# Ordering of the expert accumulation on GpSimd in a fused differential-attention and MoE layer kernel

A Trainium2 kernel in raw Bass, reviewed for correctness before it was run.

## The reference

~~~python
import numpy as np
import jax
import jax.numpy as jnp
def _softmax(x, axis=-1):
    return jax.nn.softmax(x, axis=axis)
def _gelu(x):
    return jax.nn.gelu(x, approximate=True)
def _silu(x):
    return jax.nn.silu(x)
def _sigmoid(x):
    return jax.nn.sigmoid(x)
def _layernorm(x, axis=-1, eps=1e-05):
    m = jnp.mean(x, axis=axis, keepdims=True)
    v = jnp.var(x, axis=axis, keepdims=True)
    return (x - m) / jnp.sqrt(v + eps)
def _scatter_add(tgt, idx, src, axis=0):
    return tgt.at[idx].add(src)
def _segment_sum(src, seg, n):
    return jax.ops.segment_sum(src, seg, n)
kernel_name = 'mk_sandwich_d1_jaxref_r8_d1a82f'
def setup_inputs(seed: int=0):
    np.random.seed(seed)
    _w = jnp.asarray
    def _L0_attn_setup():
        import jax, jax.numpy as jnp
        import numpy as np
        D_MODEL = 128
        N_HEADS = 16
        HEAD_DIM = D_MODEL // N_HEADS
        SCALE = HEAD_DIM ** (-0.5)
        MIN_VAL = jnp.finfo(jnp.float32).min
        def _split_heads(y):
            B, T, _ = y.shape
            return y.reshape(B, T, N_HEADS, HEAD_DIM).transpose(0, 2, 1, 3)
        key = jax.random.key(seed)
        ks = jax.random.split(key, 7)
        B, T = (1, 256)
        s = D_MODEL ** (-0.5)
        return {'x': jax.random.normal(ks[0], (B, T, D_MODEL), dtype=jnp.float32), 'Wq': jax.random.normal(ks[1], (D_MODEL, D_MODEL), dtype=jnp.float32) * s, 'Wk1': jax.random.normal(ks[2], (D_MODEL, D_MODEL), dtype=jnp.float32) * s, 'Wk2': jax.random.normal(ks[3], (D_MODEL, D_MODEL), dtype=jnp.float32) * s, 'Wv': jax.random.normal(ks[4], (D_MODEL, D_MODEL), dtype=jnp.float32) * s, 'Wo': jax.random.normal(ks[5], (D_MODEL, D_MODEL), dtype=jnp.float32) * s, 'lambda_logit': jnp.zeros((N_HEADS,), dtype=jnp.float32)}
    _L0_attn_in = _L0_attn_setup()
    def _L0_ffn_setup():
        import jax, jax.numpy as jnp
        import numpy as np
        DIM = 128
        HIDDEN = 512
        E = 8
        K = 2
        def _ffn_hidden(h, multiple_of=32):
            h = int(2 * h / 3)
            return multiple_of * ((h + multiple_of - 1) // multiple_of)
        EXP_HID = _ffn_hidden(HIDDEN)
        SH_HID = _ffn_hidden(HIDDEN // 2)
        def _swiglu(t, a, b, c):
            return jax.nn.silu(t @ a) * (t @ c) @ b
        key = jax.random.key(seed)
        ks = jax.random.split(key, 8)
        def xavier(k, shape, fan_in, fan_out):
            lim = np.sqrt(6.0 / (fan_in + fan_out)).astype(np.float32)
            return jax.random.uniform(k, shape, jnp.float32, -lim, lim)
        return {'x': jax.random.normal(ks[0], (2, 256, DIM), jnp.float32), 'gate_w': xavier(ks[1], (E, DIM), DIM, E), 'w1': xavier(ks[2], (E, DIM, EXP_HID), DIM, EXP_HID), 'w2': xavier(ks[3], (E, EXP_HID, DIM), EXP_HID, DIM), 'w3': xavier(ks[4], (E, DIM, EXP_HID), DIM, EXP_HID), 'sw1': xavier(ks[5], (DIM, SH_HID), DIM, SH_HID), 'sw2': xavier(ks[6], (SH_HID, DIM), SH_HID, DIM), 'sw3': xavier(ks[7], (DIM, SH_HID), DIM, SH_HID)}
    _L0_ffn_in = _L0_ffn_setup()
    _d = {'L0_attn_x': _L0_attn_in['x'], 'L0_attn_Wq': _L0_attn_in['Wq'], 'L0_attn_Wk1': _L0_attn_in['Wk1'], 'L0_attn_Wk2': _L0_attn_in['Wk2'], 'L0_attn_Wv': _L0_attn_in['Wv'], 'L0_attn_Wo': _L0_attn_in['Wo'], 'L0_attn_lambda_logit': _L0_attn_in['lambda_logit'], 'L0_ffn_gate_w': _L0_ffn_in['gate_w'], 'L0_ffn_w1': _L0_ffn_in['w1'], 'L0_ffn_w2': _L0_ffn_in['w2'], 'L0_ffn_w3': _L0_ffn_in['w3'], 'L0_ffn_sw1': _L0_ffn_in['sw1'], 'L0_ffn_sw2': _L0_ffn_in['sw2'], 'L0_ffn_sw3': _L0_ffn_in['sw3']}
    _x0 = _d['L0_attn_x']
    _d['L0_attn_x'] = jax.random.normal(jax.random.fold_in(jax.random.key(seed), 1), (8, 512, 128), dtype=_x0.dtype)
    del _x0
    return _d
def reference(L0_attn_x, L0_attn_Wq, L0_attn_Wk1, L0_attn_Wk2, L0_attn_Wv, L0_attn_Wo, L0_attn_lambda_logit, L0_ffn_gate_w, L0_ffn_w1, L0_ffn_w2, L0_ffn_w3, L0_ffn_sw1, L0_ffn_sw2, L0_ffn_sw3):
    def _L0_attn_ref(x, Wq, Wk1, Wk2, Wv, Wo, lambda_logit):
        import jax, jax.numpy as jnp
        import numpy as np
        D_MODEL = 128
        N_HEADS = 16
        HEAD_DIM = D_MODEL // N_HEADS
        SCALE = HEAD_DIM ** (-0.5)
        MIN_VAL = jnp.finfo(jnp.float32).min
        def _split_heads(y):
            B, T, _ = y.shape
            return y.reshape(B, T, N_HEADS, HEAD_DIM).transpose(0, 2, 1, 3)
        B, T, _ = x.shape
        q = _split_heads(x @ Wq.T)
        k1 = _split_heads(x @ Wk1.T)
        k2 = _split_heads(x @ Wk2.T)
        v = _split_heads(x @ Wv.T)
        s1 = jnp.einsum('bhqd,bhkd->bhqk', q, k1) * SCALE
        s2 = jnp.einsum('bhqd,bhkd->bhqk', q, k2) * SCALE
        causal = jnp.arange(T)[None, :] <= jnp.arange(T)[:, None]
        s1 = jnp.where(causal[None, None], s1, MIN_VAL)
        s2 = jnp.where(causal[None, None], s2, MIN_VAL)
        attn_exp = jax.nn.softmax(s1, axis=-1)
        attn_noise = jax.nn.softmax(s2, axis=-1)
        lam = jax.nn.sigmoid(lambda_logit)[None, :, None, None]
        attn = attn_exp - lam * attn_noise
        denom = jnp.maximum(jnp.sum(jnp.abs(attn), axis=-1, keepdims=True), 1e-06)
        attn = attn / denom
        out = jnp.einsum('bhqk,bhkd->bhqd', attn, v)
        out = out.transpose(0, 2, 1, 3).reshape(B, T, D_MODEL)
        return out @ Wo.T
    def _L0_ffn_ref(x, gate_w, w1, w2, w3, sw1, sw2, sw3):
        import jax, jax.numpy as jnp
        import numpy as np
        DIM = 128
        HIDDEN = 512
        E = 8
        K = 2
        def _ffn_hidden(h, multiple_of=32):
            h = int(2 * h / 3)
            return multiple_of * ((h + multiple_of - 1) // multiple_of)
        EXP_HID = _ffn_hidden(HIDDEN)
        SH_HID = _ffn_hidden(HIDDEN // 2)
        def _swiglu(t, a, b, c):
            return jax.nn.silu(t @ a) * (t @ c) @ b
        B, S, D = x.shape
        xt = x.reshape(-1, D)
        T = xt.shape[0]
        logits = xt @ gate_w.T
        scores = jax.nn.softmax(logits, axis=-1)
        topk_w, topk_i = jax.lax.top_k(scores, K)
        comb = jnp.zeros((T, E), x.dtype).at[jnp.arange(T)[:, None], topk_i].add(topk_w)
        y = jnp.zeros_like(xt)
        for e in range(E):
            y = y + comb[:, e:e + 1] * _swiglu(xt, w1[e], w2[e], w3[e])
        y = y.reshape(B, S, D)
        return y + _swiglu(x, sw1, sw2, sw3)
    x = L0_attn_x
    x = x + _layernorm(_L0_attn_ref(_layernorm(x, axis=-1), L0_attn_Wq, L0_attn_Wk1, L0_attn_Wk2, L0_attn_Wv, L0_attn_Wo, L0_attn_lambda_logit), axis=-1)
    x = x + _layernorm(_L0_ffn_ref(_layernorm(x, axis=-1), L0_ffn_gate_w, L0_ffn_w1, L0_ffn_w2, L0_ffn_w3, L0_ffn_sw1, L0_ffn_sw2, L0_ffn_sw3), axis=-1)
    return x
_drawn_inputs = setup_inputs
def setup_inputs(seed=0):
    import zlib
    import numpy as np
    out = dict(_drawn_inputs(seed))
    spreads = {'L0_attn_lambda_logit': (0.0, 0.1)}
    factors = {}
    for name, (base, spread) in spreads.items():
        noise = np.random.default_rng([zlib.crc32(name.encode()), seed]).standard_normal(out[name].shape)
        drawn = base * np.exp(spread * noise) if base else spread * noise
        out[name] = jnp.asarray(drawn.astype(out[name].dtype))
    for name, factor in factors.items():
        out[name] = (out[name] * factor).astype(out[name].dtype)
    return out
~~~

## The kernel before

This version failed with a data race:

~~~text
RaceCondition: Single-core race (core 0)
READ(yacc) without proper synchronization with prior op WRITE(yacc) which is Pool instruction #783, but this READ is only synchronized with Pool instructions through #782.
Prior Instruction I-1164 :  PL TensorTensor wait:S[pool_chain]>=36 out=[dt.float32@yacc_set:[[512, 128], [1, 512]]] in=[dt.float32@yacc_set:[[512, 128], [1, 512]], dt.float32@yexp_set+512:[[1024, 128], [1, 512]]] op=AluOpType.add  update:S[acc_done]++1
Current Instruction I-1168 :  PL TensorTensor wait:S[pool_chain]>=37 out=[dt.float32@yacc_set:[[512, 128], [1, 512]]] in=[dt.float32@yacc_set:[[512, 128], [1, 512]], dt.float32@yexp_set:[[1024, 128], [1, 512]]] op=AluOpType.add  update:S[acc_done]++1
~~~

~~~python
import concourse.bass as bass
from concourse import mybir
from contextlib import ExitStack
def diff_attention_moe_layer(nc, x, Wq, Wk1, Wk2, Wv, Wo, lam, gate_w, w1, w2, w3, sw1, sw2, sw3, out):
    fp32, bf16 = mybir.dt.float32, mybir.dt.bfloat16
    ALU, ACT, AX = mybir.AluOpType, mybir.ActivationFunctionType, mybir.AxisListType
    B, T, D = x.shape
    P = 128
    H = lam.shape[0]
    HD = D // H
    NJ = T // P
    G = 4
    NG = H // G
    STEPS = NJ * NG
    SLOTS = STEPS * G
    E, _, HID = w1.shape
    SH = sw1.shape[1]
    SCALE = float(HD) ** -0.5
    EPS = 1e-5
    PARTS = 3
    KR = PARTS * PARTS * HD
    RING = 3
    groups = [[(0, P), (P, SH - P)]] + [[(0, P), (P, P), (2 * P, HID - 2 * P)] for _ in range(E)]
    items = [(e, c, rows) for e, ch in enumerate(groups) for c, (_, rows) in enumerate(ch)]
    NI = len(items)
    last_item = {e: k for k, (e, _, _) in enumerate(items)}
    NE = len(groups)
    FIRST_SLOT, LAST_SLOT = 16, 55
    weight = lambda s: s // (G * NG) + 1
    span = sum(weight(s) for s in range(FIRST_SLOT, LAST_SLOT))
    item_at, acc = {}, 0
    for s in range(FIRST_SLOT, LAST_SLOT + 1):
        k = len(item_at)
        if k < NI and acc * (NI - 1) >= k * span:
            item_at[s] = k
        acc += weight(s)
    assert len(item_at) == NI
    slot_of = {k: s for s, k in item_at.items()}
    gate_at = {slot_of[k] + 1: k for k in range(NI)}
    DOWN_LAG = 3
    down_at = {slot_of[last_item[e]] + DOWN_LAG: e for e in range(NE)}
    comb_at = {slot_of[last_item[e]] + DOWN_LAG + 1: e for e in range(NE)}
    V_SLOT = 7
    N1_SLOT, QK_SLOTS, SPLIT_SLOTS = 8, (9, 11, 13), (14, 19, 24)
    STATS_SLOT, APPLY_SLOT = 2, 5
    FINAL_STATS, FINAL_APPLY = 61, 63
    assert max(comb_at) < FINAL_STATS
    scratch = nc.dram_tensor("qk_parts", (3, PARTS, HD, H, T), bf16).ap()
    ctx = ExitStack()
    with ctx:
        def sb(name, shape, dt=fp32):
            return ctx.enter_context(nc.sbuf_tensor(name, shape, dt))
        def bank(name):
            return ctx.enter_context(nc.psum_tensor(name, [P, 512], fp32))
        def sem(name):
            return ctx.enter_context(nc.semaphore(name))
        stacks = [sb(n, [KR, H, T], bf16) for n in ("q_stack", "k1_stack", "k2_stack")]
        ex = sb("ex", [P, 2, 2, G, T])
        xb = sb("xb", [P, G, T])
        xT = sb("xT", [P, G, T])
        vpad = sb("vpad", [P, NJ, H, 32])
        w1s, w3s = sb("w1s", [P, NI, P]), sb("w3s", [P, NI, P])
        w2s = sb("w2s", [P, NI, P])
        gact = sb("gact", [P, 2, 3, T])
        th, prod = sb("th", [P, 2, T]), sb("prod", [P, 2, T])
        n2T_new, n2T = sb("n2T_new", [P, T]), sb("n2T", [P, T])
        x1_new, x1 = sb("x1_new", [P, NJ, D]), sb("x1", [P, NJ, D])
        yacc, yexp = sb("yacc", [P, NJ, D]), sb("yexp", [P, 2, NJ, D])
        xin, n1T, xres = sb("xin", [P, NJ, D]), sb("n1T", [P, T]), sb("xres", [P, NJ, D])
        qf = sb("qf", [P, 3, T])
        parts = sb("parts", [P, 3, PARTS, T], bf16)
        osb = sb("osb", [P, NG, P])
        on = sb("on", [P, H, HD])
        ao, n2, onT = (osb[:, i, :] for i in range(3))
        wT = sb("wT", [P, 5, P])
        gT = sb("gT", [P, E])
        ident = sb("ident", [P, P])
        identb, maskb = sb("identb", [P, P], bf16), sb("maskb", [P, P], bf16)
        maskf = sb("maskf", [P, P])
        nlam = sb("nlam", [P, H])
        nm = sb("nm", [P, 2, G, 2])
        Z = sb("Z", [P, 2, 2, G])
        rz, cz, nc_ = sb("rz", [P, G]), sb("cz", [P, G]), sb("negc", [P, G])
        zg, den, rden, sab = sb("zg", [P, 2, G]), sb("den", [P, H]), sb("rden", [P, H]), sb("sab", [P, G])
        half = sb("half", [P, 4])
        kinds = ("in", "att", "x1", "out")
        bst = {k: sb(f"bst_{k}", [P, NJ, 6]) for k in kinds}
        mv = {k: sb(f"mv_{k}", [P, NJ, 2]) for k in kinds}
        ve = {k: sb(f"ve_{k}", [P, NJ]) for k in kinds}
        rstd = {k: sb(f"rstd_{k}", [P, NJ]) for k in kinds}
        lg, sc, se = sb("lg", [P, NJ, E]), sb("sc", [P, NJ, E]), sb("se", [P, NJ])
        m8, lmx = sb("m8", [P, NJ, 8]), sb("lmx", [P, NJ])
        gtv, eqv, cum, comb = sb("gtv", [P, NJ, E]), sb("eqv", [P, NJ, E]), sb("cum", [P, NJ, E]), sb("comb", [P, NJ, E])
        cgt, keep = sb("cgt", [P, NJ]), sb("keep", [P, NJ, E])
        fence_cell, xres_cell = sb("fence_cell", [P, 1]), sb("xres_cell", [P, 1])
        wload = xT[:, 0:2, :].rearrange("p a b -> p (a b)")
        S = [bank(f"S{i}") for i in range(RING)]
        TB, OB, H1B, H3B, YB = bank("TB"), bank("OB"), bank("H1B"), bank("H3B"), bank("YB")
        names = """
        ld_w ld_ffn ld_x ld_xres ld_lam pool_consts lam_exp
        s_full s_free nm_ready last_exps x_ready t_full t_evac
        proj_full proj_evac o_full o_evac  y_full h1_full h3_full h1c_ready acc_done n2t_ready n2_ready
        st_in st_att st_x1 st_out rs_in rs_att rs_x1 rs_out n1_ready xin_free xres_free
        parts_ready parts_stored parts_free stack_in_use stack_free logits_ready gexp_ready
        out_ready out_stored dve_chain pool_chain pe_setup
        qf_mono p_mono y_mono g_mono""".split()
        q = {n: sem(n) for n in names}
        stack_loaded = [sem(f"stack_loaded{g}") for g in range(NG)]
        q.update({f"stack_loaded{g}": s for g, s in enumerate(stack_loaded)})
        class Tally:
            def __init__(self, eng, rings=()):
                self.eng, self.n = eng, {}
                for name, depth in rings:
                    self.n[name] = -depth
            def next(self, name, k=1):
                self.n[name] = self.n.get(name, 0) + k
                return self.n[name]
            def wait(self, name, k=1):
                v = self.next(name, k)
                if v > 0:
                    self.eng.wait_ge(q[name], v)
            def rebase(self):
                for name, v in self.n.items():
                    if v > 0:
                        self.eng.wait_ge(q[name], v)
                        self.eng.sem_inc(q[name], -v)
                    self.n[name] = min(v, 0)
        def p_base(b):
            return NI * (b - 1)
        Y_BODY = NE + 5 * NJ
        def y_base(b):
            return 0 if isinstance(b, int) and b == 0 else b * Y_BODY - (NE + 5 + 1)
        block = ctx.enter_context(nc.Block())
        def bodies(eng, f):
            f(0, True, False, True)
            with eng.Fori(1, B - 1) as b:
                f(b, True, True, True)
            f(B - 1, True, True, False)
            f(B, False, True, False)
        def fills(n):
            return [[0, 1]] if n // NG <= 1 else [[0], [1]]
        def x_buffer(m, attn):
            return xb if attn or m < STEPS - 1 else ex[:, m % 2, 0, :, :]
        def lagged(n, i, attn, prev):
            m, h = (n - 1, 0) if i == G - 1 else (n - 2, i + 1)
            return m % STEPS, h, attn if m >= 0 else prev
        def h_banks(k, attn):
            return (H1B, H3B) if attn or k % 2 == 0 else (S[0], S[1])
        def logits_here(n, i, attn, prev):
            return n % NG == 0 and i == 0 and (prev if n <= NG else attn)
        TAIL_FILLS = ((2, 0), (2, 1), (2, 2), (3, 3))
        FILLS = sum(G * len(fills(n)) for n in range(STEPS))
        assert FILLS % RING == 0
        first_fill = [sum(G * len(fills(m)) for m in range(n)) for n in range(STEPS)]
        @block.sync
        def _(sp):
            t = Tally(sp)
            def store_parts_and_stack(wait_free):
                for m in range(3):
                    t.wait("parts_ready")
                    for i in range(PARTS):
                        sp.dma_start(scratch[m, i].rearrange("d h t -> h d t"),
                                     parts[:, m, i, :]).then_inc(q["parts_stored"], 16)
                t.wait("parts_stored", 16 * 3 * PARTS)
                sp.sem_inc(q["parts_free"], 1)
                for g in range(NG):
                    if wait_free:
                        t.wait("stack_free")
                    hs = slice(G * g, G * (g + 1))
                    for i in range(PARTS):
                        for jj in range(PARTS):
                            r = (PARTS * i + jj) * HD
                            sp.dma_start(stacks[0][r:r + HD, hs, :],
                                         scratch[0, i, :, hs, :]).then_inc(stack_loaded[g], 16)
                        r = PARTS * i * HD
                        for m in (1, 2):
                            sp.dma_start(stacks[m][r:r + PARTS * HD, hs, :],
                                         scratch[m, :, :, hs, :].rearrange("i d h t -> (i d) h t")
                                         ).then_inc(stack_loaded[g], 16)
            def load_rows(dst, b):
                return sp.dma_start(dst[:, :, :], x[b].rearrange("(j p) d -> p j d", p=P)
                                    if isinstance(b, int) else
                                    x[bass.ds(b, 1)].rearrange("a (j p) d -> (a p) j d", p=P))
            load_rows(xin, 0).then_inc(q["ld_x"], 16)
            for i, w in enumerate((Wq, Wk1, Wk2, Wv, Wo)):
                sp.dma_start(wload[:, i * P:(i + 1) * P], w).then_inc(q["ld_w"], 16)
            sp.dma_start(wload[0:E, 5 * P:6 * P], gate_w).then_inc(q["ld_w"], 16)
            load_rows(xres, 0).then_inc(q["ld_xres"], 16)
            store_parts_and_stack(False)
            def body(b, attn, prev, nxt):
                if nxt:
                    t.wait("xin_free")
                    load_rows(xin, b + 1).then_inc(q["ld_x"], 16)
                if prev and attn:
                    t.wait("xres_free")
                    load_rows(xres, b).then_inc(q["ld_xres"], 16)
                if nxt:
                    t.wait("stack_in_use")
                    store_parts_and_stack(True)
                if prev:
                    t.wait("out_ready")
                    o = out[b - 1].rearrange("(j p) d -> p j d", p=P) if isinstance(b, int) else \
                        out[bass.ds(b - 1, 1)].rearrange("a (j p) d -> (a p) j d", p=P)
                    sp.dma_start(o, yacc[:, :, :]).then_inc(q["out_stored"], 16)
                t.rebase()
            t.rebase()
            bodies(sp, body)
        @block.gpsimd
        def _(pool):
            t = Tally(pool)
            gp = nc.gpsimd
            pool.sem_inc(q["out_stored"], 16)
            def chain(ins):
                ins.then_inc(q["pool_chain"], 1)
                t.wait("pool_chain")
            def wait_mono(name, value):
                pool.wait_ge(q[name], value)
                pool.sem_inc(q["pool_chain"], 1)
                t.wait("pool_chain")
            def inv_sqrt(kind, cols, done):
                t.wait("st_" + kind)
                chain(gp.tensor_scalar(ve[kind][:, cols], mv[kind][:, cols, 1], EPS, 0.0, ALU.add, ALU.add))
                n = cols.stop - cols.start
                gp.tensor_tensor(rstd[kind][:, cols], ve[kind][:, cols], half[:, 0:n], ALU.pow).then_inc(done, 1)
            gp.memset(half[:], -0.5)
            gp.memset(ident[:], 0.0)
            chain(gp.memset(maskf[:], 0.0))
            gp.affine_select(out=ident[:, :], in_=ident[:, :], compare_op=ALU.not_equal, fill=1.0, base=0,
                             pattern=[[-1, P]], channel_multiplier=1)
            gp.affine_select(out=maskf[:, :], in_=maskf[:, :], compare_op=ALU.is_ge, fill=-3.0e38, base=0,
                             pattern=[[-1, P]], channel_multiplier=1).then_inc(q["pool_consts"], 1)
            gp.memset(w1s[:], 0.0)
            chain(gp.memset(w3s[:], 0.0))
            for src, sh, dst in ((w1, sw1, w1s), (w3, sw3, w3s)):
                flat = dst[:, 2:, :].rearrange("p (e c) n -> p e (c n)", e=E)
                pool.dma_start(flat[:, :, 0:HID], src.rearrange("e d h -> d e h")).then_inc(q["ld_ffn"], 16)
                pool.dma_start(dst[:, 0:2, :].rearrange("p c n -> p (c n)")[:, 0:SH], sh).then_inc(q["ld_ffn"], 16)
            w2e = w2s[:, 2:, :].rearrange("p (e c) n -> p e c n", e=E)
            for e, ch in enumerate(groups):
                src = sw2 if e == 0 else w2[e - 1]
                for c, (h0, rows) in enumerate(ch):
                    dst = w2s[0:rows, c, :] if e == 0 else w2e[0:rows, e - 1, c, :]
                    pool.dma_start(dst, src[h0:h0 + rows, :]).then_inc(q["ld_ffn"], 16)
            inv_sqrt("in", slice(0, NJ), q["rs_in"])
            def split(b, m, free):
                if free:
                    t.wait("parts_free")
                wait_mono("qf_mono", 3 * b + (m + 1))
                chain(gp.tensor_scalar(parts[:, m, 0, :], qf[:, m, :], 1.0, 0.0, ALU.mult, ALU.add))
                chain(gp.tensor_tensor(qf[:, m, :], qf[:, m, :], parts[:, m, 0, :], ALU.subtract))
                chain(gp.tensor_scalar(parts[:, m, 1, :], qf[:, m, :], 1.0, 0.0, ALU.mult, ALU.add))
                gp.tensor_tensor(parts[:, m, 2, :], qf[:, m, :], parts[:, m, 1, :],
                                 ALU.subtract).then_inc(q["parts_ready"], 1)
            for m in range(3):
                split(0, m, False)
            t.rebase()
            def body(b, attn, prev, nxt):
                y, pb = y_base(b), p_base(b)
                for s in range(SLOTS):
                    n, i = s // G, s % G
                    tail = (attn or n < NG) and (prev or n >= NG)
                    if tail and n % NG == 2 and i == 3:
                        inv_sqrt("att", slice(0, 1), q["rs_att"])
                    if tail and n % NG == 3 and i == 1:
                        inv_sqrt("x1", slice(0, 1), q["rs_x1"])
                    if prev and s in gate_at:
                        k = gate_at[s]
                        e, c, rows = items[k]
                        pool.wait_ge(q["p_mono"], pb + (k + 1))
                        chain(gp.tensor_tensor(th[:, k % 2, :], th[:, k % 2, :], prod[:, k % 2, :], ALU.mult))
                        gp.tensor_tensor(gact[:, e % 2, c, :], th[:, k % 2, :], prod[:, k % 2, :],
                                         ALU.add).then_inc(q["g_mono"], 1)
                    if prev and s in comb_at:
                        e = comb_at[s]
                        wait_mono("y_mono", y + (y_index(attn, prev, e) + 1))
                        if e == 0:
                            t.wait("out_stored", 16)
                            gp.tensor_scalar(yacc[:, :, :], yexp[:, 0, :, :], 1.0, 0.0, ALU.mult,
                                             ALU.add).then_inc(q["acc_done"], 1)
                        else:
                            gp.tensor_tensor(yacc[:, :, :], yacc[:, :, :], yexp[:, e % 2, :, :],
                                             ALU.add).then_inc(q["acc_done"], 1)
                    if nxt and s == STATS_SLOT:
                        inv_sqrt("in", slice(0, NJ), q["rs_in"])
                    if nxt and s in SPLIT_SLOTS:
                        m = SPLIT_SLOTS.index(s)
                        split(b + 1, m, m == 0)
                    if prev and s == FINAL_STATS:
                        inv_sqrt("out", slice(0, NJ), q["rs_out"])
                t.rebase()
            def y_index(attn, prev, e):
                s_e = slot_of[last_item[e]] + DOWN_LAG
                count = e
                for s in range(s_e + 1):
                    n, i = s // G, s % G
                    tail = (attn or n < NG) and (prev or n >= NG)
                    count += (tail and (n % NG, i) in TAIL_FILLS) + logits_here(n, i, attn, prev)
                return count
            bodies(pool, body)
            pool.wait_ge(q["out_stored"], 16)
        @block.scalar
        def _(act):
            t = Tally(act)
            act.dma_start(nlam[:, :], lam.partition_broadcast(P)).then_inc(q["ld_lam"], 16)
            act.wait_ge(q["ld_lam"], 16)
            nc.scalar.activation(nlam[:, :], nlam[:, :], ACT.Exp, scale=-1.0).then_inc(q["lam_exp"], 1)
            act.wait_ge(q["pool_consts"], 1)
            nc.scalar.copy(identb[:, :], ident[:, :])
            nc.scalar.copy(maskb[:, :], maskf[:, :]).then_inc(q["pe_setup"], 1)
            def evac(dst, src):
                t.wait("t_full")
                return nc.scalar.copy(dst, src)
            evac(wT[:, 0:4, :].rearrange("p a b -> p (a b)"), TB[:, :]).then_inc(q["t_evac"], 1)
            t.wait("t_full")
            nc.scalar.copy(wT[:, 4, :], TB[:, 0:P])
            nc.scalar.copy(gT[:, :], TB[:, P:P + E]).then_inc(q["t_evac"], 1)
            def evac_proj(dst, src, done, scale=1.0):
                t.wait("proj_full")
                if scale == 1.0:
                    nc.scalar.copy(dst, src).then_inc(q[done], 1)
                else:
                    nc.scalar.mul(dst, src, scale).then_inc(q[done], 1)
            def evac_n1():
                evac_proj(n1T[:, :], H3B[:, :], "proj_evac")
            def evac_qk(m):
                evac_proj(qf[:, m, :], (H1B, H3B)[m % 2][:, :], "qf_mono", SCALE if m == 0 else 1.0)
            evac_n1()
            for m in range(3):
                evac_qk(m)
            t.rebase()
            def exps(n, i, last):
                par, N = n % 2, P * (n // NG + 1)
                f = first_fill[n] + i * len(fills(n))
                for mats in fills(n):
                    t.wait("nm_ready")
                    for c, m in enumerate(mats):
                        ins = nc.scalar.activation(ex[:, par, m, i, 0:N], S[f % RING][:, c * N:(c + 1) * N],
                                                   ACT.Exp, bias=nm[:, par, i, m:m + 1], scale=1.0,
                                                   accum_out=Z[:, par, m, i:i + 1])
                    ins.then_inc(q["last_exps"] if last and f >= FILLS - RING else q["s_free"], 1)
                    f += 1
            def evac_x(n, i):
                N = P * (n // NG + 1)
                evac(xT[:, i, 0:N], TB[:, 0:N]).then_inc(q["t_evac"], 1)
            def body(b, attn, prev, nxt):
                gb = p_base(b)
                for s in range(SLOTS):
                    n, i = s // G, s % G
                    if attn:
                        exps(n, i, not nxt)
                    haveC = attn if n >= 2 else prev
                    m, h, have = lagged(n, i, attn, prev)
                    if have:
                        evac_x(m, h)
                    if haveC and i == 3 and n % NG == 1:
                        t.wait("o_full")
                        nc.scalar.copy(osb[:, :, :].rearrange("p a b -> p (a b)"), OB[:, :]).then_inc(q["o_evac"], 1)
                    if attn and s == V_SLOT:
                        evac_proj(vpad[:, :, :, 0:HD].rearrange("p a b c -> p (a b) c"),
                                  H1B[:, :].rearrange("p (a c) -> p a c", c=HD), "proj_evac")
                    if nxt and s == N1_SLOT:
                        evac_n1()
                    if nxt and s in QK_SLOTS:
                        evac_qk(QK_SLOTS.index(s))
                    if prev and s in item_at:
                        k = item_at[s]
                        if k >= 2:
                            act.wait_ge(q["g_mono"], gb + (k - 1))
                        t.wait("h1_full")
                        h1_bank, _ = h_banks(k, attn)
                        nc.scalar.activation(th[:, k % 2, :], h1_bank[:, :], ACT.Tanh, scale=0.5)
                        nc.scalar.mul(prod[:, k % 2, :], h1_bank[:, :], 0.5).then_inc(q["h1c_ready"], 1)
                    if prev and s == NG * G + 1:
                        t.wait("logits_ready")
                        nc.scalar.activation(sc[:, :, :].rearrange("p a b -> p (a b)"),
                                             lg[:, :, :].rearrange("p a b -> p (a b)"),
                                             ACT.Exp).then_inc(q["gexp_ready"], 1)
                t.rebase()
            bodies(act, body)
        @block.vector
        def _(dve):
            t = Tally(dve)
            v = nc.vector
            def chain(ins):
                ins.then_inc(q["dve_chain"], 1)
                t.wait("dve_chain")
            def note(ins):
                ins.then_inc(q["dve_chain"], 1)
                return t.next("dve_chain")
            def after(mark):
                dve.wait_ge(q["dve_chain"], mark)
            def stats(kind, src, cols):
                for c, a in zip(cols, src):
                    m = note(v.bn_stats(bst[kind][:, c, :], a))
                after(m)
                for c in cols:
                    ins = v.bn_aggr(mv[kind][:, c, :], bst[kind][:, c, :])
                ins.then_inc(q["st_" + kind], 1)
            def normalise(dst, src, kind, c):
                return v.tensor_scalar(dst, src, mv[kind][:, c, 0:1], rstd[kind][:, c:c + 1],
                                       ALU.subtract, ALU.mult)
            v.memset(vpad[:], 0.0)
            chain(v.memset(keep[:], 1.0))
            chain(v.memset(keep[:, :, 0:1], 0.0))
            def fence():
                chain(v.memset(fence_cell[:, :], 0.0))
            def ln_in_stats():
                t.wait("ld_x", 16)
                stats("in", [xin[:, j, :] for j in range(NJ)], range(NJ))
            def ln_in_apply():
                t.wait("rs_in")
                for j in range(NJ):
                    ins = normalise(xin[:, j, :], xin[:, j, :], "in", j)
                ins.then_inc(q["n1_ready"], 1)
            ln_in_stats()
            ln_in_apply()
            dve.wait_ge(q["lam_exp"], 1)
            chain(v.tensor_scalar(nlam[:, :], nlam[:, :], 1.0, None, ALU.add))
            chain(v.reciprocal(nlam[:, :], nlam[:, :]))
            chain(v.tensor_scalar(nlam[:, :], nlam[:, :], -1.0, None, ALU.mult))
            t.rebase()
            def row_max(n, i):
                par, N = n % 2, P * (n // NG + 1)
                f = first_fill[n] + i * len(fills(n))
                for mats in fills(n):
                    t.wait("s_full")
                    v.tensor_reduce(nm[:, par, i, mats[0]:mats[-1] + 1],
                                    S[f % RING][:, 0:len(mats) * N].rearrange("p (m n) -> p m n", n=N),
                                    AX.X, ALU.max, negate=True).then_inc(q["nm_ready"], 1)
                    f += 1
            def coefs_and_abs_sums(n, haveB, haveC):
                m, par = (n - 1) % STEPS, (n - 1) % 2
                g = m % NG
                if haveB:
                    note(v.reciprocal(rz[:, :], Z[:, par, 1, :]))
                    note(v.tensor_scalar(zg[:, par, :], Z[:, par, 0, :], 1e-6, None, ALU.mult))
                    note(v.tensor_tensor(cz[:, :], nlam[:, G * g:G * g + G], Z[:, par, 0, :], ALU.mult))
                if haveC:
                    if not haveB:
                        note(v.memset(fence_cell[:, :], 0.0))
                    N = P * ((n - 2) % STEPS // NG + 1)
                    after(t.n["dve_chain"])
                    src = x_buffer((n - 2) % STEPS, haveB)
                    note(v.tensor_reduce(sab[:, :], src[:, :, 0:N], AX.X, ALU.add, apply_absolute_value=True))
                if haveB:
                    if not haveC:
                        after(t.n["dve_chain"])
                    mark = note(v.tensor_tensor(nc_[:, :], cz[:, :], rz[:, :], ALU.mult))
                    after(mark)
            def denominators(m):
                g = m % NG
                after(t.n["dve_chain"])
                note(v.tensor_tensor(den[:, G * g:G * g + G], sab[:, :], zg[:, m % 2, :], ALU.max))
            def combine(m, h, dst):
                par, N = m % 2, P * (m // NG + 1)
                v.scalar_tensor_tensor(out=dst[:, h, 0:N], in0=ex[:, par, 1, h, 0:N],
                                       scalar=nc_[:, h:h + 1], in1=ex[:, par, 0, h, 0:N],
                                       op0=ALU.mult, op1=ALU.add).then_inc(q["x_ready"], 1)
            def tail_slot(n, i):
                jt = (n // NG - 1) % NJ
                if n % NG == 2 and i == 0:
                    after(t.n["dve_chain"])
                    chain(v.reciprocal(rden[:, :], den[:, :]))
                    t.wait("y_full")
                    v.tensor_tensor(on[:, :, :], YB[:, :].rearrange("p (h d) -> p h d", d=32)[:, :, 0:HD],
                                    rden[:, :].unsqueeze(2).broadcast_to([P, H, HD]),
                                    ALU.mult).then_inc(q["y_mono"], 1)
                if n % NG == 2 and i == 1:
                    t.wait("y_full")
                    v.tensor_copy(onT[:, :], YB[:, 0:P]).then_inc(q["y_mono"], 1)
                if n % NG == 2 and i == 2:
                    t.wait("y_full")
                    v.tensor_copy(ao[:, :], YB[:, 0:D]).then_inc(q["y_mono"], 1)
                    fence()
                    stats("att", [ao[:, :]], [0])
                if n % NG == 3 and i == 0:
                    t.wait("rs_att")
                    chain(normalise(ao[:, :], ao[:, :], "att", 0))
                    if jt == 0:
                        t.wait("ld_xres", 16)
                    chain(v.tensor_tensor(x1_new[:, jt, :], ao[:, :], xres[:, jt, :], ALU.add))
                    stats("x1", [x1_new[:, jt, :]], [0])
                if n % NG == 3 and i == 2:
                    t.wait("rs_x1")
                    normalise(n2[:, :], x1_new[:, jt, :], "x1", 0).then_inc(q["n2_ready"], 1)
                    if jt == NJ - 1:
                        v.memset(xres_cell[:, :], 0.0).then_inc(q["xres_free"], 1)
                if n % NG == 3 and i == 3:
                    t.wait("y_full")
                    v.tensor_copy(n2T_new[:, jt * P:(jt + 1) * P], YB[:, 0:P]).then_inc(q["y_mono"], 1)
                    if jt == NJ - 1:
                        fence()
                        v.tensor_copy(n2T[:, :], n2T_new[:, :]).then_inc(q["n2t_ready"], 1)
                        v.tensor_copy(x1[:, :, :], x1_new[:, :, :])
            def read_logits(jt):
                t.wait("y_full")
                v.tensor_copy(lg[:, jt, :], YB[:, 0:E]).then_inc(q["y_mono"], 1)
            def router_exp():
                fence()
                chain(v.tensor_reduce(lmx[:, :], lg[:, :, :], AX.X, ALU.max))
                v.tensor_tensor(lg[:, :, :], lg[:, :, :], lmx[:, :].unsqueeze(2).broadcast_to([P, NJ, E]),
                                ALU.subtract).then_inc(q["logits_ready"], 1)
            def router_top2():
                t.wait("gexp_ready")
                chain(v.tensor_reduce(se[:, :], sc[:, :, :], AX.X, ALU.add))
                chain(v.reciprocal(se[:, :], se[:, :]))
                chain(v.tensor_tensor(sc[:, :, :], sc[:, :, :], se[:, :].unsqueeze(2).broadcast_to([P, NJ, E]), ALU.mult))
                for j in range(NJ):
                    m = note(v.max(m8[:, j, :], sc[:, j, :]))
                after(m)
                second = m8[:, :, 1:2].broadcast_to([P, NJ, E])
                v.tensor_tensor(gtv[:, :, :], sc[:, :, :], second, ALU.is_gt)
                v.tensor_tensor(cgt[:, :], m8[:, :, 0], m8[:, :, 1], ALU.is_gt)
                m = note(v.tensor_tensor(eqv[:, :, :], sc[:, :, :], second, ALU.is_equal))
                after(m)
                m = note(v.tensor_copy(comb[:, :, :], eqv[:, :, :]))
                after(m)
                chain(v.tensor_tensor(comb[:, :, 0], eqv[:, :, 0], cgt[:, :], ALU.add))
                flat = "p a b -> p (a b)"
                chain(v.tensor_tensor_scan(cum[:, :, :].rearrange(flat), keep[:, :, :].rearrange(flat),
                                           comb[:, :, :].rearrange(flat), 0.0, ALU.mult, ALU.add))
                chain(v.scalar_tensor_tensor(out=eqv[:, :, :].rearrange(flat), in0=cum[:, :, :].rearrange(flat),
                                             scalar=2.0, in1=eqv[:, :, :].rearrange(flat),
                                             op0=ALU.is_le, op1=ALU.mult))
                chain(v.tensor_tensor(gtv[:, :, :], gtv[:, :, :], eqv[:, :, :], ALU.add))
                chain(v.tensor_tensor(comb[:, :, :], gtv[:, :, :], sc[:, :, :], ALU.mult))
            def body(b, attn, prev, nxt):
                for s in range(SLOTS):
                    n, i = s // G, s % G
                    tail = (attn or n < NG) and (prev or n >= NG)
                    haveB, haveC = attn if n >= 1 else prev, attn if n >= 2 else prev
                    if attn:
                        row_max(n, i)
                    if i == 2:
                        if haveB and not attn:
                            t.wait("last_exps", RING)
                        coefs_and_abs_sums(n, haveB, haveC)
                    m, h, have = (n - 1, i - 2, haveB) if i >= 2 else (n - 2, i + 2, haveC)
                    if have:
                        combine(m % STEPS, h, x_buffer(m % STEPS, attn))
                    if haveC and i == 3:
                        denominators((n - 2) % STEPS)
                    if prev and s in comb_at:
                        e = comb_at[s]
                        t.wait("y_full")
                        if e >= 2:
                            dve.wait_ge(q["acc_done"], e - 1)
                        dst = yexp[:, e % 2, :, :]
                        src = YB[:, :].rearrange("p (j d) -> p j d", j=NJ)
                        if e == 0:
                            v.tensor_copy(dst, src).then_inc(q["y_mono"], 1)
                        else:
                            v.tensor_tensor(dst, src, comb[:, :, e - 1:e].broadcast_to([P, NJ, D]),
                                            ALU.mult).then_inc(q["y_mono"], 1)
                    if prev and s in gate_at:
                        k = gate_at[s]
                        t.wait("h1c_ready")
                        t.wait("h3_full")
                        v.tensor_tensor(prod[:, k % 2, :], prod[:, k % 2, :], h_banks(k, attn)[1][:, :],
                                        ALU.mult).then_inc(q["p_mono"], 1)
                    if tail:
                        tail_slot(n, i)
                    if logits_here(n, i, attn, prev):
                        read_logits((n // NG - 2) % NJ)
                    if prev and s == NG * G + 1:
                        router_exp()
                    if prev and s == NG * G + 3:
                        router_top2()
                    if nxt and s == STATS_SLOT:
                        ln_in_stats()
                    if nxt and s == APPLY_SLOT:
                        ln_in_apply()
                    if prev and s == FINAL_STATS:
                        dve.wait_ge(q["acc_done"], NE)
                        t.next("acc_done", NE)
                        stats("out", [yacc[:, j, :] for j in range(NJ)], range(NJ))
                    if prev and s == FINAL_APPLY:
                        t.wait("rs_out")
                        for j in range(NJ):
                            m = note(normalise(yacc[:, j, :], yacc[:, j, :], "out", j))
                        after(m)
                        v.tensor_tensor(yacc[:, :, :], yacc[:, :, :], x1[:, :, :],
                                        ALU.add).then_inc(q["out_ready"], 1)
                t.rebase()
            bodies(dve, body)
        @block.tensor
        def _(pe):
            t = Tally(pe, [("t_evac", 1), ("s_free", RING)])
            mm, tr = nc.tensor.matmul, nc.tensor.transpose
            def t_fill_wait():
                t.wait("t_evac")
            def t_fill_keep():
                pe.wait_ge(q["t_evac"], t.n["t_evac"] + 1)
            pe.wait_ge(q["ld_w"], 6 * 16)
            pe.wait_ge(q["pe_setup"], 1)
            t_fill_wait()
            for i in range(4):
                last = tr(TB[:, i * P:(i + 1) * P], wload[:, i * P:(i + 1) * P], ident[:, :])
            last.then_inc(q["t_full"], 1)
            t_fill_wait()
            tr(TB[:, 0:P], wload[:, 4 * P:5 * P], ident[:, :])
            tr(TB[:, P:P + E], wload[0:E, 5 * P:6 * P], ident[0:E, 0:E]).then_inc(q["t_full"], 1)
            def n1_transposes():
                t.wait("n1_ready")
                for j in range(NJ):
                    last = tr(H3B[:, j * P:(j + 1) * P], xin[:, j, :], ident[:, :])
                last.then_inc(q["proj_full"], 1)
            def project(m, b):
                bank, half_t = (H1B, H3B)[m % 2], T // 2
                if m == 2:
                    pe.wait_ge(q["qf_mono"], 3 * b + 1)
                first = mm(bank[:, 0:half_t], wT[:, m, :], n1T[:, 0:half_t], start=True, stop=True)
                if m == 0:
                    first.then_inc(q["xin_free"], 1)
                mm(bank[:, half_t:T], wT[:, m, :], n1T[:, half_t:T], start=True, stop=True).then_inc(q["proj_full"], 1)
            n1_transposes()
            t.wait("proj_evac")
            t_fill_keep()
            for m in range(3):
                project(m, 0)
            t.rebase()
            def scores(n, i, signal=None):
                j, h = n // NG, G * (n % NG) + i
                N = P * (j + 1)
                f = first_fill[n] + i * len(fills(n))
                for mats in fills(n):
                    t.wait("s_free")
                    for c, m in enumerate(mats):
                        first = mm(S[f % RING][:, c * N:(c + 1) * N], stacks[0][:, h, j * P:(j + 1) * P],
                                   stacks[1 + m][:, h, 0:N], start=True, stop=False)
                        if signal:
                            first.then_inc(q[signal], 1)
                            signal = None
                        last = mm(S[f % RING][:, (c + 1) * N - P:(c + 1) * N], identb[:, :], maskb[:, :],
                                  start=False, stop=True)
                    last.then_inc(q["s_full"], 1)
                    f += 1
            def transposes(m, h, src, signal=None):
                t.wait("x_ready")
                t_fill_wait()
                for c in range(m // NG + 1):
                    last = tr(TB[:, c * P:(c + 1) * P], src[:, h, c * P:(c + 1) * P], ident[:, :])
                    if signal and c == 0:
                        last.then_inc(q[signal], 1)
                last.then_inc(q["t_full"], 1)
            def values(n):
                j, g = n // NG, n % NG
                t_fill_keep()
                for c in range(j + 1):
                    for i in range(G):
                        last = mm(OB[32 * i:32 * i + 32, g * P:(g + 1) * P], vpad[:, c, G * g + i, :],
                                  xT[:, i, c * P:(c + 1) * P], start=(c == 0), stop=(c == j))
                if g == NG - 1:
                    last.then_inc(q["o_full"], 1)
            def body(b, attn, prev, nxt):
                pb, yb = p_base(b), y_base(b)
                yn = 0
                def y_wait():
                    nonlocal yn
                    first = isinstance(b, int) and b == 0 and yn == 0
                    if not first:
                        pe.wait_ge(q["y_mono"], yb + yn)
                    yn += 1
                for s in range(SLOTS):
                    n, i = s // G, s % G
                    tail = (attn or n < NG) and (prev or n >= NG)
                    haveC = attn if n >= 2 else prev
                    jt = (n // NG - 1) % NJ
                    if attn:
                        if n < NG and i == 0:
                            t.wait(f"stack_loaded{n}", 16 * PARTS * (PARTS + 2))
                        scores(n, i, "stack_in_use" if nxt and n == NG - 1 and i == 0 else None)
                    if tail and n % NG == 2 and i == 0:
                        y_wait()
                        t.wait("o_evac")
                        for g in range(NG):
                            last = tr(YB[:, g * P:(g + 1) * P], osb[:, g, :], ident[:, :])
                        last.then_inc(q["y_full"], 1)
                    if tail and n % NG == 2 and i == 1:
                        y_wait()
                        tr(YB[:, 0:P], on[:, :, :].rearrange("p h d -> p (h d)"), ident[:, :]).then_inc(q["y_full"], 1)
                    if tail and n % NG == 2 and i == 2:
                        y_wait()
                        mm(YB[:, 0:D], onT[:, :], wT[:, 4, :], start=True, stop=True).then_inc(q["y_full"], 1)
                    if tail and n % NG == 3 and i == 3:
                        y_wait()
                        t.wait("n2_ready")
                        tr(YB[:, 0:P], n2[:, :], ident[:, :]).then_inc(q["y_full"], 1)
                    if logits_here(n, i, attn, prev):
                        y_wait()
                        jl = (n // NG - 2) % NJ
                        mm(YB[:, 0:E], n2T_new[:, jl * P:(jl + 1) * P], gT[:, :], start=True,
                           stop=True).then_inc(q["y_full"], 1)
                    if haveC and i == 3:
                        values((n - 2) % STEPS)
                    m, h, have = lagged(n, i, attn, prev)
                    if have:
                        transposes(m, h, x_buffer(m, attn), "stack_free" if nxt and n >= STEPS - NG and i == 3 else None)
                    if attn and s == V_SLOT:
                        for j in range(NJ):
                            last = mm(H1B[:, j * P:(j + 1) * P], n1T[:, j * P:(j + 1) * P], wT[:, 3, :],
                                      start=True, stop=True)
                        last.then_inc(q["proj_full"], 1)
                    if nxt and s == N1_SLOT:
                        n1_transposes()
                    if attn and s == QK_SLOTS[0]:
                        t.wait("proj_evac", 2 if nxt else 1)
                    if nxt and s in QK_SLOTS:
                        project(QK_SLOTS.index(s), b + 1)
                    if prev and s in down_at:
                        e = down_at[s]
                        y_wait()
                        pe.wait_ge(q["g_mono"], pb + (last_item[e] + 1))
                        for j in range(NJ):
                            for c, (_, rows) in enumerate(groups[e]):
                                k = last_item[e] - len(groups[e]) + 1 + c
                                last = mm(YB[:, j * P:(j + 1) * P], gact[0:rows, e % 2, c, j * P:(j + 1) * P],
                                          w2s[0:rows, k, :], start=(c == 0), stop=(c == len(groups[e]) - 1))
                        last.then_inc(q["y_full"], 1)
                    if prev and s in item_at:
                        k = item_at[s]
                        if k == 0:
                            t.wait("n2t_ready")
                            if nxt:
                                pe.wait_ge(q["qf_mono"], 3 * (b + 1) + 3)
                        elif attn:
                            pe.wait_ge(q["p_mono"], pb + k)
                        elif k >= 2:
                            pe.wait_ge(q["p_mono"], pb + (k - 1))
                        h1_bank, h3_bank = h_banks(k, attn)
                        mm(h1_bank[:, :], w1s[:, k, :], n2T[:, :], start=True, stop=True).then_inc(q["h1_full"], 1)
                        mm(h3_bank[:, :], w3s[:, k, :], n2T[:, :], start=True, stop=True).then_inc(q["h3_full"], 1)
                if attn and not prev:
                    pe.wait_ge(q["ld_ffn"], 16 * (4 + NI))
                t.rebase()
            bodies(pe, body)
_INS = ['L0_attn_x', 'L0_attn_Wq', 'L0_attn_Wk1', 'L0_attn_Wk2', 'L0_attn_Wv', 'L0_attn_Wo', 'L0_attn_lambda_logit',
        'L0_ffn_gate_w', 'L0_ffn_w1', 'L0_ffn_w2', 'L0_ffn_w3', 'L0_ffn_sw1', 'L0_ffn_sw2', 'L0_ffn_sw3']
_OUT = ((8, 512, 128), 'float32')
def kernel(**inputs):
    import numpy as _np
    import concourse.bacc as _bacc
    from concourse import mybir as _mybir
    from concourse.bass_utils import run_bass_kernel_spmd as _run
    nc = _bacc.Bacc("TRN2", target_bir_lowering=False, num_devices=1)
    arrays, args = {}, []
    for name in _INS:
        a = _np.ascontiguousarray(inputs[name])
        arrays[name] = a
        args.append(nc.dram_tensor(name, a.shape, _mybir.dt.from_np(a.dtype), kind="ExternalInput").ap())
    out = nc.dram_tensor("out", _OUT[0], _mybir.dt.from_np(_np.dtype(_OUT[1])), kind="ExternalOutput").ap()
    diff_attention_moe_layer(nc, *args, out)
    r = _run(nc, [arrays], core_ids=[0])
    return r.results[0]["out"]
~~~

## The change

The kernel runs eight batches of differential attention followed by a top-2 mixture of experts. One batch's expert work overlaps the next batch's attention, and GpSimd sums the nine expert outputs into `yacc`. The change places a small chained memset on GpSimd ahead of each accumulating add. The add then waits until all earlier GpSimd work, including the previous add into `yacc`, has completed. It follows the pattern of the vector engine's `fence()` and needs one extra one-column cell.

~~~diff
--- before.py
+++ after.py
@@ -91,9 +91,9 @@
         lg, sc, se = sb("lg", [P, NJ, E]), sb("sc", [P, NJ, E]), sb("se", [P, NJ])
         m8, lmx = sb("m8", [P, NJ, 8]), sb("lmx", [P, NJ])
         gtv, eqv, cum, comb = sb("gtv", [P, NJ, E]), sb("eqv", [P, NJ, E]), sb("cum", [P, NJ, E]), sb("comb", [P, NJ, E])
         cgt, keep = sb("cgt", [P, NJ]), sb("keep", [P, NJ, E])
-        fence_cell, xres_cell = sb("fence_cell", [P, 1]), sb("xres_cell", [P, 1])
+        fence_cell, xres_cell, pool_cell = (sb(f"{n}_cell", [P, 1]) for n in ("fence", "xres", "pool"))
         wload = xT[:, 0:2, :].rearrange("p a b -> p (a b)")
         S = [bank(f"S{i}") for i in range(RING)]
         TB, OB, H1B, H3B, YB = bank("TB"), bank("OB"), bank("H1B"), bank("H3B"), bank("YB")
         names = """
@@ -277,8 +277,9 @@
                             t.wait("out_stored", 16)
                             gp.tensor_scalar(yacc[:, :, :], yexp[:, 0, :, :], 1.0, 0.0, ALU.mult,
                                              ALU.add).then_inc(q["acc_done"], 1)
                         else:
+                            chain(gp.memset(pool_cell[:, :], 0.0))
                             gp.tensor_tensor(yacc[:, :, :], yacc[:, :, :], yexp[:, e % 2, :, :],
                                              ALU.add).then_inc(q["acc_done"], 1)
                     if nxt and s == STATS_SLOT:
                         inv_sqrt("in", slice(0, NJ), q["rs_in"])
~~~

## The check

The check is the build for the chip, then a run in the instruction-level simulator with its race detector on. The run must end, and the outputs must be finite and agree with the reference within bounds. The ways it can end:

A. it passes
B. a data race: two accesses to the same memory (SBUF, PSUM or DRAM) that nothing orders, a PSUM bank conflict among them
C. a semaphore race: a wait that different increments can meet, or an increment or clear that is not ordered with a wait and can change what the wait sees
D. deadlock or hang: instructions wait on each other for ever, whether the build finds the cycle, the simulator stops, or the run times out
E. NaN or inf turns up in an output or on the way
F. wrong values: finite, but they differ from the reference by more than the check allows
G. a read of memory that was never written or still holds another tile's data, or an access out of bounds
H. the build refuses the kernel: no space, an operand or instruction that the hardware rules do not allow, or a check of the builder such as low-precision accumulation
I. the chip stops the program with an error

## The review, before the run

**Where the old race sat.** The slot tables give `comb_at` = 23, 29, 36, 40, 45, 49, 53, 56, 59, and the last gate falls at slot 56. Between experts 7 and 8 there is therefore no gate with its `chain`. In bodies with `attn`, slot 59 runs `inv_sqrt("att", ...)` first, and its chain covers the gap. In `f(B, False, True, False)` that tail is off.

The reported waits confirm this. Two `inv_sqrt` chains, 26 gates and 8 `wait_mono` steps make `pool_chain>=36` for expert 7, and one more makes 37 for expert 8. The race was thus the last add of the last body, and all earlier work had already run under the detector.

**Does the memset close it?** `wait_mono` raises `pool_chain` from the sequencer, which says nothing about the previous add. The new `chain(gp.memset(pool_cell[:, :], 0.0))` raises it on the memset's completion, and the add waits for that value. The Trainium skill's GPSIMD Engine Reference says that consecutive Pool instructions are no barrier between cores, but that an instruction completes only when all eight cores are done. Each core works in order, so a completed memset implies a completed add. The detector already accepts this form: in the final body, adds 0 to 7 were ordered only by a later gate's chained `th` multiply.

**Counts on `pool_chain`.** The sequencer step gives v and the memset gives v+1, both through `t.wait`. No other increment is outstanding, so each wait has one way to be met. `rebase` subtracts the tallied total, which now includes eight more per body with `prev`.

**`pool_cell`.** Only GpSimd writes it and nothing reads it. Each memset is waited on before the next, so there is no write-after-write hazard.

**`yexp` read.** The `y_mono` wait comes earlier in the same queue, so the add inherits it through the memset. `split` does the same with `qf` across several chained steps. For expert 8 in the last body, `y_index` is 8 + 4 tails + 2 logits = 14. The wait is therefore for the 15th fill, and that body makes 15. `y_base(8)` = 8·29 − 15 = 217, which agrees with 14 + 7·29.

**`yexp` reuse.** `dve.wait_ge(q["acc_done"], e - 1)` makes add e−2 finish before its buffer is rewritten. This holds with a slower GpSimd.

**Code not yet reached in the last body.** `FINAL_STATS` waits for `acc_done` 9, and nine adds supply it. `inv_sqrt("out")`, the four normalisations with `after(m)`, the `x1` add, `out_ready` and the store match bodies 1 to 7. `x1` was copied at slot 15, with many chain waits since.

**`out_stored`.** The initial 16 and one store per body are consumed one body late. The final `wait_ge(q["out_stored"], 16)` therefore catches the last store.

**Slower GpSimd elsewhere.** `th` reuse is guarded by `g_mono` k−1. `gact` reuse is ordered because the down projection of e−2 precedes the items of e on TensorE; the closest case is slot 52 against slot 53. No new cyclic wait appears.

**Space.** The raw total is about 211,600 bytes per partition against about 212,800 usable. Four more bytes fit, also when small tensors are padded to 32 bytes. The three-way generator unpack yields three tensors.

**Numerics.** These were traced against the reference:
- The 72-row stack holds all nine products of the bf16 parts.
- `nc_` = −λ·Z0/Z1, and `den` = max(Σ|x|, 1e-6·Z0).
- The gate formula 0.5·h1·h3·(1+tanh(h1/2)) is SiLU times h3.
- The top-2 tie count uses `cum <= 2`.
- The last body's in-place `ex` buffer for step 15 is used consistently by `combine`, `sab` and `transposes`.
- Unused hidden columns of `w1s` and `w3s` are zeroed, and `w2s` is read only on `0:rows`.

**Least trust.** The end of the last body, from slot 59 on, deserves the least trust. It runs without the attention work whose chains hide gaps elsewhere, and the final values had not been compared before. No open gap was found there.

A 90%, B 4%, C 1%, D 1%, E 0.5%, F 2.5%, G 0.5%, H 0.5%, I 0%

Forecast: A

## The result

The version passed the check.

## Why

**The reported pair.** The slot tables put the accumulations at slots 23, 29, 36, 40, 45, 49, 53, 56 and 59. The 26 gates end at slot 56, and at slot 56 the gate stands before the accumulation in code order. Nothing with a `chain` therefore lies between the adds of experts 7 and 8 unless attention work supplies it.

In a body with `attn`, slot 59 first runs `inv_sqrt("att", slice(0, 1), q["rs_att"])`, whose first instruction is chained. In `f(B, False, True, False)` the tail condition is false there. The old waits fit that body: two `inv_sqrt` chains, 26 gates and eight `wait_mono` steps give 36 for expert 7, and one more gives 37 for expert 8.

**Why the old wait was empty.** The step from 36 to 37 came from `pool.sem_inc(q["pool_chain"], 1)` on the sequencer. It carries the `y_mono` condition but no completion of the previous add. The tool text says so: the read was synchronized "only ... through #782", and the write was #783.

**Why the new wait orders it.** `chain(gp.memset(pool_cell[:, :], 0.0))` raises `pool_chain` when the memset completes, and the next add waits for that value. The memset follows the previous add in the GpSimd queue. By count, expert 8 in the last body now waits for 45: two `inv_sqrt` steps, 26 gates, nine `wait_mono` steps and eight memsets.

The earlier run shows that the detector accepts this kind of order. In the last body, between each two accumulations up to expert 7, GpSimd ran only gates and the sequencer step, and the detector went on to report expert 8. A gate touches `th` and `gact`, not `yacc`. Its completion reaches the next add through the chained multiply, and also through `g_mono`, other engines and `p_mono` or `y_mono`. The waited-on completion of an unrelated later instruction was thus already enough, though that run does not test the chained multiply by itself.

**Counts.** The sequencer step and the memset each pass through `t.wait` before the next increment, so no wait can be met by another increment. `rebase` subtracts what the tally counted. A memset with `then_inc` but without the matching wait would leave the semaphore ahead of the tally, and later waits could be met early. A memset with neither increment nor wait would have left the old gap. Neither variant was run.

**The `e == 0` branch.** It has no memset and needs none. `t.wait("out_stored", 16)` puts the overwrite behind the previous store of `yacc`. That store follows `out_ready`, which follows DVE's wait for all nine `acc_done`.

**Reuse of `yexp`.** From e = 2 on, DVE waits with `dve.wait_ge(q["acc_done"], e - 1)` before it rewrites a half, so add e−2 is complete; for e = 0 and 1 its `FINAL_STATS` wait in the body before covers this. On the other side, `wait_mono("y_mono", ...)` precedes the memset and the add. For expert 8 in the last body the target is 217 + 15, and that body makes exactly 15 fills.

**What the evidence does not settle.** Only the memset before expert 8 in the last body is shown to be needed. Keeping that one and dropping the others was not run. The pass covers the rest of the last body and the final values, but the runs do not show how close the numbers lie to the bounds, nor what the added waits cost in time.

## On a chip

The GPSIMD Engine Reference of the Trainium skill warns of stale reads on silicon when a Pool instruction reads partitions that another core wrote; these adds stay within each core's own partitions, so nothing shown tells whether the old order would have gone wrong on a chip. That a completed memset implies landed writes of the earlier add is inferred from that page's account of completion and in-order cores, not from a chip run. Accuracy of the ScalarE tables for `Exp` and `Tanh` on silicon is likewise untested here.

## The review in hindsight

The forecast was right. The deciding step was to reproduce the old waits 36 and 37 from the slot tables, which pinned the race to the last add of the last body. It then noticed that the detector had already accepted the earlier adds of that body behind "a later gate's chained `th` multiply". That made the memset close to a form already tested, though the word "only" in the review overlooks the second route through `g_mono`. Checking the code after slot 59 and the `out_stored` balance covered by reading what the old report did not show to have run; the `y_base` total confirmed the wait in front of the last add.

Another step was firmer than its evidence. That "all earlier work had already run under the detector" holds for GpSimd up to that add, but the report does not show how far the other engines had come. The conclusion did not depend on it, since the later stages were traced separately.

## What to carry to other kernels

When a wait is raised by the sequencer alone, check which instruction's completion it stands for; it may stand for none. In a pipeline whose stages switch off in the last trip, recheck each ordering that rested on another stage's chained instruction, since it vanishes with that stage. A chained dummy instruction queued after the write and waited on before the read closed such a gap here in the simulator, with its increment and its wait counted together.
